# A change to a kernel

A Trainium2 kernel in raw Bass. Each change is traced through the code before it is run; then its result is given, and at the end why.

## The inputs

From the reference program:

~~~python
kernel_name = 'mk_xattn_seq_d2_seqx_r4_a4f9e6'
~~~

The reference program's inputs, by name, type and shape:

~~~text
x: float32 [2, 1024, 256]
ctx_1024: float32 [2, 77, 256]
L0_xattn_Wq: float32 [256, 256]
L0_xattn_bq: float32 [256]
L0_xattn_Wk: float32 [256, 256]
L0_xattn_bk: float32 [256]
L0_xattn_Wv: float32 [256, 256]
L0_xattn_bv: float32 [256]
L1_xattn_sa_in_w: float32 [768, 256]
L1_xattn_sa_in_b: float32 [768]
L1_xattn_sa_out_w: float32 [256, 256]
L1_xattn_sa_out_b: float32 [256]
L1_xattn_ln1_g: float32 [256]
L1_xattn_ln1_b: float32 [256]
L1_xattn_cq_w: float32 [256, 256]
L1_xattn_cq_b: float32 [256]
L1_xattn_ck_w: float32 [256, 256]
L1_xattn_ck_b: float32 [256]
L1_xattn_cv_w: float32 [256, 256]
L1_xattn_cv_b: float32 [256]
L1_xattn_co_w: float32 [256, 256]
L1_xattn_co_b: float32 [256]
L1_xattn_ln2_g: float32 [256]
L1_xattn_ln2_b: float32 [256]
L1_xattn_w1: float32 [1024, 256]
L1_xattn_b1: float32 [1024]
L1_xattn_w2: float32 [256, 1024]
L1_xattn_b2: float32 [256]
L1_xattn_ln3_g: float32 [256]
L1_xattn_ln3_b: float32 [256]
~~~

## The kernel

This version passes the check below. Parts that the changes do not touch are left out, as marked.

~~~python
import itertools
import numpy as np
import concourse.bass as bass
from concourse import mybir
from contextlib import ExitStack
FP32 = mybir.dt.float32
BF16 = mybir.dt.bfloat16
F32R = mybir.dt.float32r
ALU = mybir.AluOpType
ACT = mybir.ActivationFunctionType
AX = mybir.AxisListType
BATCH, SEQ, DIM = 2, 1024, 256
HEADS = 16
HD = DIM // HEADS
CTX = 77
TOK = BATCH * SEQ
FF = 1024
EPS = 1e-5
SCALE = HD ** -0.5
P = 128
KC = DIM // P
NT = TOK // P
BLK = 512
NB = TOK // BLK
TPB = BLK // P
QUAD = 4
NG = BATCH * HEADS // QUAD
HALVES = SEQ // BLK
NQ = NG * HALVES
PARTS = 3
BANDS = [(0, 0), (0, 1), (0, 2), (1, 0), (1, 1), (2, 0)]
SROWS = len(BANDS) * HD
MROWS = SROWS + PARTS
PAIR = QUAD // 2
NHEAD = P // HD
HALF = P // 2
HPARTS = 2
K_BANDS, Q_BANDS = (0, 0, 1), (0, 1, 0)
HROWS = len(K_BANDS) * HD
HMROWS = HROWS + HPARTS
TWO_ONES = float(np.array([0x3F803F80], np.uint32).view(np.float32)[0])
SB = 4
C_BQ0, C_BK0, C_SAQ, C_SAK, C_CQ, C_CK, C_G1, C_B1, C_G2, C_B2, C_G3, C_B3, C_F1 = range(0, 26, 2)
B_V0, B_VS, B_SO, B_CV, B_CO, B_F2 = range(6)
PER = {"proj_q0": 2, "proj_k0": 2, "proj_kc": 2, "vals_c": 4, "t_ln1": 2, "proj_q1": 2,
       "proj_k1": 2, "vals_s": 4, "t_a1": 2, "out_1": 4, "t_ln2": 2, "proj_q2": 2,
       "t_a2": 2, "out_2": 4, "t_ln3": 2, "up": 8, "down": 4}
def block_of(stage, tb, first=0, count=None):
    return [(stage, tb, i) for i in range(first, first + (count or PER[stage]))]
def chunks(i, *stages, tb):
    return [(stage, tb, i) for stage in stages]
def one_in_two(first, work):
    return {first + 2 * n: [w] for n, w in enumerate(work)}
UNDER_A0 = {
    **{n: [("load", n), ("pads", "a1", n)] for n in range(NB)},
    8: [("load", 4), ("load", 5)],
    9: [("x1", 0)],
    10: [("norm", 0, 0), ("x1", 1), ("load", 6), ("load", 7)],
    11: [("norm", 0, 1)] + block_of("t_ln1", 0),
    12: block_of("proj_q1", 0) + block_of("t_ln1", 1),
    13: block_of("proj_k1", 0),
    14: block_of("proj_q1", 1),
    15: block_of("proj_k1", 1),
}
UNDER_A1 = {
    **one_in_two(67, block_of("t_a1", 0) + block_of("out_1", 0) + [("stats", 1, 0)]
                 + block_of("t_a1", 1) + [("norm", 1, 0)] + block_of("out_1", 1) + [("stats", 1, 1)]
                 + block_of("t_ln2", 0) + [("norm", 1, 1)] + chunks(0, "proj_q2", tb=0) + block_of("t_ln2", 1)
                 + chunks(0, "proj_q2", tb=1) + chunks(1, "proj_q2", tb=0) + chunks(1, "proj_q2", tb=1)),
    98: [("pads", "a2", 0), ("keys", "a2")],
    112: [("pads", "a2", 1)],
    114: [("values", "a2", 0)],
    115: [("stack", "a2", 0)],
    118: [("stack", "a2", 1)],
    119: [("max", "a2", 0), ("max", "a2", 1)],
    120: [("max", "a2", 2), ("max", "a2", 3)],
    121: [("max", "a2", 4), ("max", "a2", 5)],
    122: [("rows", "a2", 0), ("max", "a2", 6), ("max", "a2", 7)],
    123: block_of("t_a1", 2) + [("max", "a2", 8), ("max", "a2", 9)],
    124: [("rows", "a2", 1), ("max", "a2", 10), ("max", "a2", 11)] + block_of("out_1", 2, 0, 1),
    125: block_of("out_1", 2, 1, 2),
    126: block_of("out_1", 2, 3, 1) + [("stats", 1, 2)],
    127: [("norm", 1, 2), ("stack", "a2", 2)],
    128: [("stack", "a2", 3)],
    130: block_of("t_ln2", 2),
}
UNDER_A2 = {
    0: block_of("t_a1", 3) + block_of("out_1", 3) + [("stats", 1, 3), ("pads", "a2", 2)],
    1: chunks(0, "proj_q2", tb=2) + [("norm", 1, 3)],
    2: block_of("t_ln2", 3) + chunks(0, "proj_q2", tb=3),
    3: chunks(1, "proj_q2", tb=2) + chunks(1, "proj_q2", tb=3),
    9: block_of("t_a2", 0),
    10: block_of("t_a2", 1) + block_of("out_2", 0, 0, 2),
    11: block_of("out_2", 0, 2, 2) + [("stats", 2, 0)] + block_of("out_2", 1, 0, 2),
    12: block_of("out_2", 1, 2, 2) + [("stats", 2, 1)],
    13: [("norm", 2, 0)],
    14: [("norm", 2, 1)] + block_of("t_ln3", 0),
    15: block_of("t_ln3", 1),
}
CHORES = ("x1", "stats", "norm", "load", "keys", "stack", "pads", "values")
class Attention:
    def __init__(self, index, key_tiles, keys, lead, rows_ahead, rows_at, buffers, banks, under, split_by, lag):
        self.name = f"a{index}"
        self.kt = key_tiles
        self.keys = keys
        self.steps = NQ * key_tiles
        self.last = self.steps + 3
        self.whole = key_tiles > 1
        self.units = TPB * (PAIR * (SEQ // BLK) if self.whole else 1)
# ... lines 110 to 117 left out
        self.before = [("max", self.name, u) for u in range(lead)]
        for q in range(rows_ahead):
            self.before.insert(min((q + 1) * self.units + (4 if self.whole else 2), lead) + q, ("rows", self.name, q))
        self.q0, self.g0, self.t0 = index * NQ, index * NG, 0
    def units_of(self, t):
        n = self.units // self.kt
        return range(self.lead + t * n, min(self.lead + (t + 1) * n, NQ * self.units))
    def side(self, t):
        q, kt = divmod(t, self.kt)
        n = self.units // self.kt
        work = [((i + 1) * QUAD // n - 1, ("max", self.name, u)) for i, u in enumerate(self.units_of(t))]
        if kt == self.rows_at and q + self.rows_ahead < NQ:
            work.append((2, ("rows", self.name, q + self.rows_ahead)))
        if t >= 2 and (t - 2) % self.kt == self.kt - 1 and (t - 2) // self.kt < NQ:
            work.append((3, ("out", self.name, (t - 2) // self.kt)))
        more = [w for w in self.under.get(t, []) if w[0] not in CHORES]
        work += [(min(i, QUAD - 1) if len(more) > 1 else 2, w) for i, w in enumerate(more)]
        return sorted(work, key=lambda w: w[0])
    def stacks_at(self, t):
        at = {g: HALVES * self.kt * (g - self.buffers + 1) for g in range(self.buffers, NG)}
        for k in range(NQ // BATCH * self.kt):
            for w in self.products(k):
                for g in range(QUAD + 2 * w[2], QUAD + 2 * w[2] + 2) if w[0][:5] == "proj_" else []:
                    at[g] = max(at[g], k + self.lag[1])
        return [g for g, k in at.items() if t == k]
    def products(self, t):
        return [w for w in self.under.get(t, []) if w[0] in PER]
    def chores(self, t):
        return [w for w in self.under.get(t, []) if w[0] in CHORES]
A0 = Attention(0, 1, CTX, lead=12, rows_ahead=2, rows_at=0, buffers=4, banks=4, under=UNDER_A0,
               split_by=("pool", "dve"), lag=(0, 1))
A1 = Attention(1, SEQ // P, P, lead=26, rows_ahead=1, rows_at=4, buffers=3, banks=2, under=UNDER_A1,
               split_by=("pool", "pool"), lag=(1, 2))
A2 = Attention(2, 1, CTX, lead=12, rows_ahead=2, rows_at=0, buffers=4, banks=4, under=UNDER_A2,
               split_by=("dve", "dve"), lag=(0, 0))
A1.t0 = A0.steps
A2.t0 = A0.steps + A1.steps
ATT = {att.name: att for att in (A0, A1, A2)}
AFTER_GROUP = {("a1", 1): (A0, 7), ("a1", 2): (A0, 7), ("a2", "keys"): (A1, 5),
               ("a2", 0): (A1, 5), ("a2", 1): (A1, 6), ("a2", 2): (A1, 6), ("a2", 3): (A1, 7)}
BEFORE_A0 = [("proj_k0", 0), ("proj_q0", 0), ("keys", "a0"), ("proj_q0", 1), ("stack", "a0", 0), ("vals_c", 0),
             ("values", "a0", 0), ("stack", "a0", 1), ("proj_q0", 2), ("stack", "a0", 2), ("proj_q0", 3),
             ("side", A0, 0, len(A0.before)), ("stack", "a0", 3)]
BEFORE_A1 = [("stack", "a1", 0), ("vals_s", 0), ("x1", 2), ("vals_s", 1), ("x1", 3),
             ("norm", 0, 2), ("side", A1, 0, 2), ("t_ln1", 2),
             ("norm", 0, 3), ("side", A1, 2, 4), ("t_ln1", 3), ("pads", "a1", NB)]
SPREAD = [(stage, tb, i, 1) for stage, tb in (("proj_q1", 2), ("proj_k1", 2), ("proj_q1", 3), ("proj_k1", 3))
          for i in range(KC)]
BEFORE_A1 += [w for i, chunk in enumerate(SPREAD) for w in (("side", A1, 2 * i + 4, 2 * i + 6), chunk)]
BEFORE_A1 += [("values", "a1", 0), ("proj_kc", 0), ("side", A1, 2 * len(SPREAD) + 4, len(A1.before)), ("stack", "a1", 1),
              ("vals_s", 2), ("vals_s", 3), ("stack", "a1", 2)]
BEFORE_A2 = []
AFTER_A2 = [("t_a2", 2), ("t_a2", 3), ("up", 0), ("out_2", 2), ("out_2", 3), ("norm", 2, 2), ("norm", 2, 3),
            ("up", 1), ("down", 0), ("t_ln3", 2), ("t_ln3", 3), ("up", 2), ("down", 1), ("up", 3),
            ("down", 2), ("down", 3)]
PLAN = [(BEFORE_A0, A0), (BEFORE_A1, A1), (BEFORE_A2, A2), (AFTER_A2, None)]
BOTH_DVE, BOTH_POOL = ("dve", "dve"), ("pool", "pool")
def ring_split_by(stage, tb):
    return BOTH_DVE if stage == "proj_k0" or stage == "proj_q0" and tb < 3 else BOTH_POOL
def last_half(tb):
    return (tb // HALVES) * (NQ // BATCH) + (QUAD - 1) * HALVES + tb % HALVES
def xattn_kernel(nc, xT_d, x_d, cT_d, ident_d, cols_d, rows_d, wq0, wk0, wv0, sa_w, so_w,
                 cqw, ckw, cvw, cow, w1, w2, out):
    q_parts = nc.dram_tensor("q_parts", [2, PARTS, BATCH * DIM, SEQ], BF16).ap()
    q_rows = nc.dram_tensor("q_rows", [BATCH * HEADS, HPARTS * HD, SEQ], FP32).ap()
    k_rows = nc.dram_tensor("k_rows", [BATCH * HEADS, HPARTS * HD, SEQ], FP32).ap()
    c_parts = nc.dram_tensor("c_parts", [2, PARTS, DIM, BATCH * CTX], BF16).ap()
    ctx = ExitStack()
    with ctx:
        def sb(name, shape, dt=FP32):
            return ctx.enter_context(nc.sbuf_tensor(name, shape, dt))
        def sem(name):
            return ctx.enter_context(nc.semaphore(name))
        fm = sb("fm", [P, KC, TOK])
        X = sb("X", [P, NT, DIM])
        A = sb("A", [P, NT, DIM])
        V = sb("V", [P, NG, SEQ // P, QUAD * HD])
        w_1 = V[:, 0:NG // 2].rearrange("p a b c -> p (a b c)").rearrange("p (k f) -> p k f", k=KC)
        w_2 = V[:, NG // 2:NG].rearrange("p a b c -> p (a b c)").rearrange("p (k f) -> p k f", k=FF // P)
        early = sb("early", [P, KC, 10 * DIM])
        w_q0, w_k0, w_v0, w_cq, w_ck, w_cv, w_so = [early[:, :, n * DIM:(n + 1) * DIM] for n in range(7)]
        w_sa = early[:, :, 7 * DIM:10 * DIM]
        w_co = sb("w_co", [P, KC, DIM])
        ctxT = sb("ctxT", [P, KC, BATCH * CTX])
        Vc = sb("Vc", [P, 2, BATCH, DIM])
        stacks = sb("stacks", [P, A1.buffers, 2, PAIR, SEQ], F32R)
        Kst = [stacks[:, n, 0] for n in range(A1.buffers)]
        Qst = [stacks[:, n, 1] for n in range(A1.buffers)]
        def short_stack(tile):
            return tile.bitcast(BF16).rearrange("p (h t) -> p h t", h=QUAD)
        Kb = [short_stack(tile.rearrange("p n t -> p (n t)")) for tile in Kst]
        Qb = [short_stack(tile.rearrange("p n t -> p (n t)")) for tile in Qst]
        Vb = [short_stack(V[:, n * (NG // 2):(n + 1) * (NG // 2)].rearrange("p a b c -> p (a b c)")) for n in range(2)]
        Kc = Kb[2].rearrange("p h t -> p (h t)")[:, 0:HEADS * BATCH * CTX] \
            .rearrange("p (h t) -> p h t", h=HEADS)
        QST = {"a0": [Vb[0], Vb[1], Qb[2], Qb[1]], "a1": Qst, "a2": [Qb[2], Qb[0], Kb[0], Qb[1]]}
# ... lines 214 to 238 left out
        stats = sb("stats", [P, NT, 6])
        mv = sb("mv", [P, NT, 2])
        rstd = sb("rstd", [P, NT])
        nexp = sb("nexp", [P, NT])
        SM = ctx.enter_context(nc.psum_tensor("SM", [P, 4, BLK], FP32))
        ST = ctx.enter_context(nc.psum_tensor("ST", [P, 3, BLK], FP32))
        PV = ctx.enter_context(nc.psum_tensor("PV", [P, BLK], FP32))
        ring = [ST[:, 0, :], ST[:, 1, :], ST[:, 2, :], PV[:, :]]
        def side_bank(att, w):
            n = 4 // att.banks
            k = (PLACE[w] - SIDE_0[att.name]) % att.banks
            return SM[:, k * n:(k + 1) * n, :].rearrange("p n c -> p (n c)")
        def values_of(t):
            b, i = divmod(t, SEQ // P)
            return V[:, b * QUAD:(b + 1) * QUAD, i, :]
        in_k0 = sem("in_k0")
        in_ctx = sem("in_ctx")
        in_ident = sem("in_ident")
        in_xT = [sem(f"in_xT{n}") for n in range(NB)]
        in_x = sem("in_x")
        in_w = sem("in_w")
        in_cols = sem("in_cols")
        in_b = sem("in_b")
        in_ffn = sem("in_ffn")
        ident_ready = sem("ident_ready")
        bias_scaled = sem("bias_scaled")
        pool_step = sem("pool_step")
        pad_ready = sem("pad_ready")
        out_done = sem("out_done")
        mm_ready = sem("mm_ready")
        q32_ready = sem("q32_ready")
        fm_ready = sem("fm_ready")
        v_ready = sem("v_ready")
        x_added = [sem(f"x{n}_added") for n in range(4)]
        hid_ready = sem("hid_ready")
        x1_ready = sem("x1_ready")
        part1_ready = sem("part1_ready")
        part2_ready = sem("part2_ready")
        rest_ready = {"dve": sem("rest_ready_v"), "pool": sem("rest_ready_p")}
        parts_ready = {"dve": sem("parts_ready_v"), "pool": sem("parts_ready_p")}
        parts_stored = [sem(f"parts_stored{n}") for n in range(SB)]
        stat_ready = sem("stat_ready")
        mv_ready = sem("mv_ready")
# ... lines 282 to 296 left out
        vst_ready = sem("vst_ready")
        st_done = sem("st_done")
        exp_done = sem("exp_done")
        pv_done = sem("pv_done")
# ... lines 301 to 305 left out
        BEFORE = {"a1": "a0", "a2": "a1"}
        LAST_CHUNK = {"a0": "proj_q0", "a1": "proj_k1", "a2": "proj_q2"}
        PADS = {"a1": [3, 4, 4], "a2": [5, 6, 6, 7]}
        QP = {"a0": q_parts[0], "a1": q_rows, "a2": q_parts[1]}
        KP = {"a0": c_parts[0], "a1": k_rows, "a2": c_parts[1]}
        VC = {"a0": Vc[:, 0], "a2": Vc[:, 1]}
        SPLITS = {
# ... lines 313 to 319 left out
        BANDED = {"proj_q1": range(HPARTS), "proj_k1": range(HPARTS)}
        GAINS = {"t_ln1": (C_G1, C_B1), "t_ln2": (C_G2, C_B2), "t_ln3": (C_G3, C_B3)}
        READER = {"vals_c": v_ready, "vals_s": v_ready, "out_1": x_added[1], "out_2": x_added[2], "down": x_added[3],
                  "up": hid_ready}
        READ, PLACE, CHUNK, REST, DONE, NTH, CHUNKS = {}, {}, {}, {}, {}, {}, []
        ring_order, counts, SIDE_0, RING_END = [], {}, {}, {}
        def enlist_chunk(w, engines):
            n = CHUNK[w] = len(CHUNK)
            kind = "banded" if w[0] in BANDED else "short"
            NTH[n] = counts[kind] = counts.get(kind, 0) + 1
            CHUNKS.append(w)
            if w[0] in BANDED:
                return
            for at, ready, engine in ((REST, rest_ready, engines[0]), (DONE, parts_ready, engines[1])):
                k = counts[ready[engine].name] = counts.get(ready[engine].name, 0) + 1
                at[n] = (ready[engine], k)
        def enlist_side(att, w):
            PLACE[w] = counts["side"]
            counts["side"] += 1
            READ[w] = (side_read, counts["side"])
            if w[0] in SPLITS:
                enlist_chunk(w, att.split_by)
# ... lines 342 to 364 left out
        def side_in_bank(w):
            return side_done, PLACE[w] + 1
        def input_of(w):
            stage, tb, _i = w
            if stage in GAINS:
                return norm_ready, (int(stage[-1]) - 1) * NT + (tb + 1) * TPB
            if stage in ("t_a1", "t_a2"):
                return READ["out", "a" + stage[-1], last_half(tb)]
            if stage == "proj_q0":
                return in_xT[tb], 32 if tb == 0 else 16
            if stage == "down":
                return hid_ready, (tb + 1) * (FF // P)
            before = {"proj_q1": "t_ln1", "proj_k1": "t_ln1", "vals_s": "t_ln1", "proj_q2": "t_ln2",
                      "out_1": "t_a1", "out_2": "t_a2", "up": "t_ln3"}
            if stage in before:
                return READ[before[stage], tb, KC - 1]
            return (in_k0, 16 * 2) if stage == "proj_k0" else (in_ctx, 16 * 3)
        def width_of(w):
            return BLK if SPLITS[w[0]][4] == "x" else BATCH * CTX
        def stored(eng, w):
            for k in range(SB):
                if CHUNK[w] >= k:
                    eng.wait_ge(*store_of(CHUNK[w] - (CHUNK[w] - k) % SB))
        def store_of(n):
            return parts_stored[n % SB], 16 * sum(len(BANDED.get(w[0], (0,))) for w in CHUNKS[n % SB:n + 1:SB])
        def buffer_free(eng, n):
            if n >= SB:
                eng.wait_ge(*(store_of(n - SB) if CHUNKS[n][0] in BANDED or CHUNKS[n - SB][0] in BANDED else REST[n - SB]))
        def rows_sent(att, q):
            before = {"a0": 0, "a1": 16 * NQ // 2, "a2": 16 * (1 + QUAD) * NQ // 2}[att.name]
            return rows_in[q % 2], before + 16 * (QUAD if att.whole else 1) * (q // 2 + 1)
        def short_of(att, q):
            return q if att is A0 else NQ + q
        block = ctx.enter_context(nc.Block())
        @block.sync
        def _(sp):
            def load(tile, src, done):
                sp.dma_start(tile, src.rearrange("(k p) n -> p k n", p=P)).then_inc(done, 16)
            load(ctxT[:, :, :], cT_d, in_k0)
            load(w_k0[:, :, :], wk0, in_k0)
            load(w_q0[:, :, :], wq0, in_xT[0])
            for tb in range(NB):
                columns = slice(tb * BLK, (tb + 1) * BLK)
                load(fm[:, :, columns], xT_d[:, columns], in_xT[tb])
                if tb == 1:
                    sp.dma_start(bc[:, :, :], rows_d.rearrange("a n -> (a n)").partition_broadcast(P)
                                 .rearrange("p (a n) -> p a n", a=6)).then_inc(in_b, 16)
                    load(w_v0[:, :, :], wv0, in_ctx)
                    load(w_cv[:, :, :], cvw, in_ctx)
                    load(w_ck[:, :, :], ckw, in_ctx)
            def late_load(what):
                if what < NB:
                    tokens = slice(what * TPB, (what + 1) * TPB)
                    sp.dma_start(X[:, tokens, :], x_d.rearrange("(t p) d -> p t d", p=P)[:, tokens, :]) \
                      .then_inc(in_x, 16)
                else:
                    tile, src = ((w_sa, sa_w), (w_so, so_w), (w_cq, cqw), (w_co, cow))[what - NB]
                    load(tile[:, :, :], src, in_w)
            def store_parts(w):
                stage, tb, mc = w
                n, width = CHUNK[w], width_of(w)
                if stage in BANDED:
                    b, c = divmod(tb * BLK, SEQ)
                    dst = SPLITS[stage][5][b * HEADS + mc * NHEAD:b * HEADS + (mc + 1) * NHEAD, :, c:c + width]
                    sp.wait_ge(*READ[w])
                    for part in BANDED[stage]:
                        sp.dma_start(dst[:, part * HD:(part + 1) * HD, :], parts32[:, n % SB, part, :].bitcast(FP32)) \
                          .then_inc(parts_stored[n % SB], 16)
                    return
                if width == BLK:
                    b, c = divmod(tb * BLK, SEQ)
                    dst = SPLITS[stage][5][:, b * DIM + mc * P:b * DIM + (mc + 1) * P, c:c + width]
                else:
                    dst = SPLITS[stage][5][:, mc * P:(mc + 1) * P, :]
                sp.wait_ge(*DONE[n])
                sp.dma_start(dst.rearrange("r p t -> p r t"), split[:, n % SB, :, 0:width]) \
                  .then_inc(parts_stored[n % SB], 16)
            def stack(att, g):
                n = g % att.buffers
                if g >= att.buffers:
                    sp.wait_ge(st_done, (att.t0 + (g - att.buffers + 1) * HALVES * att.kt) * QUAD)
                elif (att.name, g) in AFTER_GROUP:
                    old, last = AFTER_GROUP[att.name, g]
                    sp.wait_ge(st_done, (old.t0 + (last + 1) * HALVES * old.kt) * QUAD)
                if g % 2 == 0:
                    stored(sp, (LAST_CHUNK[att.name], 2 * (g // QUAD) + 1, g % QUAD // 2))
                if att.whole:
                    if g < att.buffers:
                        sp.wait_ge(pad_ready, PADS["a1"][g])
                    heads = slice(g * QUAD, (g + 1) * QUAD)
                    for side in range(2):
                        low = side * HALF
                        sp.dma_start(Qst[n][low + HROWS:low + HMROWS, :, :].rearrange("r n t -> r (n t)")
                                     .rearrange("r (c t) -> r c t", t=P).bitcast(FP32),
                                     zeros[:, :].unsqueeze(1).to_broadcast([HPARTS, PAIR * SEQ // P, P])) \
                          .then_inc(stack_in[att.name][n], 16)
                        both, high = slice(0, HPARTS * HD), slice(0, HD)
                        for tile, src, at in ((Qst[n], q_rows, (0, HPARTS * HD)), (Kst[n], k_rows, (HD, 0))):
                            for rows, first in zip((both, high), at):
                                sp.dma_start(tile[low + first:low + first + rows.stop, :, :].bitcast(FP32),
# ... lines 465 to 473 left out
            def chore(w):
                att = ATT[w[1]] if w[0] in ("keys", "stack") else None
                if w[0] == "keys":
                    if att is A0:
                        stored(sp, ("proj_k0", 0, 1))
                    else:
                        old, last = AFTER_GROUP["a2", "keys"]
                        sp.wait_ge(st_done, (old.t0 + (last + 1) * HALVES * old.kt) * QUAD)
                    for band, (kpart, _qpart) in enumerate(BANDS):
                        sp.dma_start(Kc[band * HD:(band + 1) * HD, :, :],
# ... lines 484 to 502 left out
            def between(stages):
                for stage, tb, *more in stages:
                    if stage == "side":
                        for w in tb.before[more[0]:more[1]]:
                            side(w)
                    elif stage in SPLITS:
                        for w in block_of(stage, tb, *more):
                            store_parts(w)
                    elif stage in CHORES:
                        chore((stage, tb, *more))
            def attention(att):
                for t in range(att.last):
# ... lines 515 to 524 left out
                    for g in att.stacks_at(t):
                        stack(att, g)
            between(BEFORE_A0)
            attention(A0)
            between(BEFORE_A1)
            attention(A1)
            sp.wait_ge(vst_ready, A1.g0 + NG)
            load(w_1, w1, in_ffn)
            load(w_2, w2, in_ffn)
            between(BEFORE_A2)
            attention(A2)
            for t in range(NT):
                sp.wait_ge(x_added[3], t + 1)
                sp.dma_start(out[t * P:(t + 1) * P, :], X[:, t, :]).then_inc(out_done, 16)
            sp.wait_ge(out_done, 16 * NT)
        @block.tensor
        def _(pe):
            mm = nc.tensor.matmul
            BY_TOKEN = {"vals_s": (w_sa, 2 * DIM), "out_1": (w_so, 0), "out_2": (w_co, 0)}
            def product(w, ps):
                stage, tb, i = w
                if i == 0:
                    pe.wait_ge(*input_of(w))
                if w == ("proj_q1", 0, 0):
                    pe.wait_ge(in_w, 16 * 4)
                if stage in SPLITS:
                    weight, w0, *_r = SPLITS[stage]
                    width = width_of(w)
                    src, c0 = (fm, tb * BLK) if width == BLK else (ctxT, 0)
                    for k in range(KC):
                        last = mm(ps[:, 0:width], weight[:, k, w0 + i * P:w0 + (i + 1) * P],
                                  src[:, k, c0:c0 + width], start=(k == 0), stop=(k == KC - 1))
                elif stage[:2] == "t_":
                    for n in range(TPB):
                        last = nc.tensor.transpose(ps[:, n * P:(n + 1) * P],
                                                   A[:, tb * TPB + n, i * P:(i + 1) * P], ident[:, :])
                elif stage in BY_TOKEN:
                    weight, w0 = BY_TOKEN[stage]
                    t0 = (tb * TPB + i) * P
                    for k in range(KC):
                        last = mm(ps[:, 0:DIM], fm[:, k, t0:t0 + P], weight[:, k, w0:w0 + DIM],
                                  start=(k == 0), stop=(k == KC - 1))
                elif stage == "vals_c":
                    weight, b = (w_v0, w_cv)[i // BATCH], i % BATCH
                    for k in range(KC):
                        last = mm(ps[0:CTX, 0:DIM], ctxT[:, k, b * CTX:(b + 1) * CTX], weight[:, k, :],
                                  start=(k == 0), stop=(k == KC - 1))
                elif stage == "up":
                    for k in range(KC):
                        last = mm(ps[:, 0:BLK], w_1[:, k, i * P:(i + 1) * P], fm[:, k, tb * BLK:(tb + 1) * BLK],
                                  start=(k == 0), stop=(k == KC - 1))
                else:
                    for f in range(FF // P):
# ... lines 578 to 580 left out
            def keys_of(att, g, h, kt):
                if att.whole:
                    return Kst[g % att.buffers][h % 2 * HALF:(h % 2 + 1) * HALF, h // 2, kt * P:(kt + 1) * P]
                b, h0 = g // QUAD, (g % QUAD) * QUAD
                return Kc[:, h0 + h, b * CTX:(b + 1) * CTX]
            def side(host, w):
                i, first = PLACE[w], SIDE_0[host.name]
                if i - first >= host.banks:
                    pe.wait_ge(side_read, i - host.banks + 1)
                elif first > 0:
                    pe.wait_ge(side_read, first)
                ps = side_bank(host, w)
                kind = w[0]
                att, which = (ATT[w[1]], w[2]) if kind in ("max", "rows", "out") else (None, None)
                if kind == "max":
                    q, v = divmod(which, att.units)
                    g, j = divmod(q, HALVES)
                    Q = QST[att.name][g % att.buffers]
                    if which == 0 and not att.whole:
                        pe.wait_ge(keys_in, 16 * len(BANDS) * (1 if att is A0 else 2))
                    if v == 0 and j == 0:
                        pe.wait_ge(stack_in[att.name][g % att.buffers],
                                   16 * (10 if att.whole else len(BANDS)) * (g // att.buffers + 1))
                    if att.whole:
# ... lines 605 to 615 left out
                elif kind == "rows":
                    if PLACE[w] < A0.lead + 2:
                        pe.wait_ge(ident_ready, 1)
                    pe.wait_ge(mp_ready, att.q0 + which + 1)
                    if att.whole:
                        last = nc.tensor.transpose(ps[0:TPB * HPARTS * QUAD, 0:P], mp32[:, which % 2, :].bitcast(FP32),
# ... lines 622 to 625 left out
                elif kind == "out":
                    pe.wait_ge(pv_out, att.q0 + which + 1)
                    for n in range(TPB):
                        last = nc.tensor.transpose(ps[:, n * P:(n + 1) * P],
# ... lines 630 to 633 left out
            def between(stages):
                for stage, tb, *more in stages:
                    if stage == "side":
                        for w in tb.before[more[0]:more[1]]:
                            side(tb, w)
                    elif stage in PER:
                        for w in block_of(stage, tb, *more):
                            r = PLACE[w]
                            if r >= len(ring):
                                pe.wait_ge(*READ[ring_order[r - len(ring)]])
                            product(w, ring[r % len(ring)]).then_inc(mm_ready, 1)
            def ring_empty(att):
                for w in ring_order[RING_END[att.name] - len(ring):RING_END[att.name]]:
                    pe.wait_ge(*READ[w])
            def attention(att):
                def scores(t, h):
                    q, kt = divmod(t, att.kt)
                    g, j = divmod(q, HALVES)
                    n = (att.t0 + t) * QUAD + h
                    if kt == 0 and h == 0:
                        pe.wait_ge(*rows_sent(att, q))
                    if n >= 3:
                        pe.wait_ge(exp_done, n - 2)
                    rows, at = (slice(h % 2 * HALF, (h % 2 + 1) * HALF), h // 2) if att.whole else (slice(0, P), h)
                    mm(ST[0:att.keys, n % 3, :], keys_of(att, g, h, kt),
                       QST[att.name][g % att.buffers][rows, at, j * BLK:(j + 1) * BLK], start=True, stop=True) \
                        .then_inc(st_done, 1)
                def values(t, first, count):
                    q, kt = divmod(t, att.kt)
                    g = q // HALVES
                    if kt == 0 and first == 0:
                        pe.wait_ge(vst_ready, att.g0 + g + 1)
                        if att.q0 + q >= 1:
                            pe.wait_ge(pv_out, att.q0 + q)
                    if first == 0:
                        pe.wait_ge(exp_done, (att.t0 + t + 1) * QUAD)
                    queries = slice(first, first + count)
                    for h in range(QUAD):
# ... lines 672 to 675 left out
                ring_empty(att)
                pe.wait_ge(pad_ready, 2)
                for t in range(att.last):
                    work = att.side(t)
# ... lines 680 to 700 left out
            attention(A2)
            pe.wait_ge(in_ffn, 32)
            between(AFTER_A2)
        @block.scalar
        def _(act):
# ... lines 706 to 710 left out
            def first_part(w):
                n, width = CHUNK[w], width_of(w)
                act.wait_ge(*READ[w])
                if n >= SB:
                    act.wait_ge(*store_of(n - SB))
                act_fn(split[:, n % SB, 0, 0:width], q32[:, n % SB, 0:width], ACT.Copy).then_inc(part1_ready, 1)
            def high(w, ps):
                n = CHUNK[w]
                c = SPLITS[w[0]][2] + w[2]
                buffer_free(act, n)
                act_fn(parts32[:, n % SB, 0, :], ps[:, 0:BLK], ACT.Identity, bias=cols[:, c:c + 1]).then_inc(high_ready, 1)
            def second_part(w):
                n, width = CHUNK[w], width_of(w)
                act.wait_ge(*REST[n])
                act_fn(split[:, n % SB, 1, 0:width], r32[:, n % SB, 0:width], ACT.Copy).then_inc(part2_ready, 1)
            def send_rows(w):
                att, q = ATT[w[1]], w[2]
                g, j = divmod(q, HALVES)
                if j == 0 and g < att.buffers:
                    act.wait_ge(pad_ready, 1 if att is A0 else PADS["a2"][g])
                act.wait_ge(*READ[w])
                act.dma_start(QST[att.name][g % att.buffers][SROWS:MROWS, :, j * BLK:(j + 1) * BLK],
                              mrow[:, q % 2, :]).then_inc(rows_in[q % 2], 16)
# ... lines 734 to 769 left out
            def values_out(att, q):
                act.wait_ge(pv_done, att.t0 + (q + 1) * att.kt)
                if q >= 2:
                    act.wait_ge(*side_in_bank(("out", att.name, q - 2)))
                elif att is not A0:
                    act.wait_ge(*side_in_bank(("out", BEFORE[att.name], NQ + q - 2)))
                act_fn(pvT[:, q % 2, :], PV[:, :], ACT.Copy).then_inc(pv_out, 1)
            def attention(att):
                for t in range(att.last):
# ... lines 779 to 781 left out
                    for h in range(QUAD):
                        if t < att.steps:
                            n = (att.t0 + t) * QUAD + h
                            act.wait_ge(st_done, n + 1)
                            act_fn(prob[0:att.keys, t % 2, h, :], ST[0:att.keys, n % 3, :], ACT.Exp,
                                   scale=SCALE if att.whole else 1.0).then_inc(exp_done, 1)
# ... lines 788 to 811 left out
        def _(dve):
            vec = nc.vector
            def groups_of(x):
                return x.rearrange("p (g c) -> p g c", g=QUAD)
            def read_out(w, ps):
# ... lines 817 to 844 left out
                n = {"out_1": 1, "out_2": 2, "down": 3}[stage]
                dve.wait_ge(bias_added, (n - 1) * NB + tb + 1)
                return vec.tensor_tensor(X[:, t, :], ps[:, 0:DIM], X[:, t, :], ALU.add)
            def statistics(n, tb):
                for i in range(TPB):
                    t = tb * TPB + i
                    if n == 0:
                        dve.wait_ge(x1_ready, t + 1)
                    else:
                        dve.wait_ge(*READ[f"out_{n}", tb, i])
                    vec.bn_stats(stats[:, t, :], X[:, t, :]).then_inc(stat_ready, 1)
                for t in range(tb * TPB, (tb + 1) * TPB):
                    dve.wait_ge(stat_ready, n * NT + t + 1)
                    vec.bn_aggr(mv[:, t, :], stats[:, t, :]).then_inc(mv_ready, 1)
            def chore(w):
                if w[0] == "x1":
                    tb = w[1]
                    dve.wait_ge(in_x, 16 * NB)
                    dve.wait_ge(*READ["out", "a0", last_half(tb)])
                    for t in range(tb * TPB, (tb + 1) * TPB):
# ... lines 865 to 868 left out
                elif w[0] == "norm":
                    n, tb = w[1], w[2]
                    dve.wait_ge(rstd_ready, n * NB + tb + 1)
                    for t in range(tb * TPB, (tb + 1) * TPB):
                        vec.tensor_scalar(A[:, t, :], X[:, t, :], mv[:, t, 0:1], rstd[:, t:t + 1],
# ... lines 874 to 921 left out
            def rest(w):
                n, width = CHUNK[w], width_of(w)
                dve.wait_ge(part1_ready, NTH[n])
                vec.tensor_tensor(r32[:, n % SB, 0:width], q32[:, n % SB, 0:width],
                                  split[:, n % SB, 0, 0:width], ALU.subtract).then_inc(REST[n][0], 1)
            def third_part(w):
                n, width = CHUNK[w], width_of(w)
                dve.wait_ge(part2_ready, NTH[n])
                vec.tensor_tensor(split[:, n % SB, 2, 0:width], r32[:, n % SB, 0:width],
                                  split[:, n % SB, 1, 0:width], ALU.subtract).then_inc(DONE[n][0], 1)
            def between(stages):
                for stage, tb, *more in stages:
# ... lines 934 to 938 left out
                    elif stage in BANDED:
                        for w in block_of(stage, tb, *more):
                            dve.wait_ge(mm_ready, PLACE[w] + 1)
                            read_out(w, ring[PLACE[w] % len(ring)]).then_inc(low_ready, 1)
                    elif stage in SPLITS:
                        if ring_split_by(stage, tb) == BOTH_DVE:
# ... lines 945 to 948 left out
                    elif stage in READER and stage != "up":
                        for w in block_of(stage, tb, *more):
                            dve.wait_ge(mm_ready, PLACE[w] + 1)
                            read_out(w, ring[PLACE[w] % len(ring)]).then_inc(READ[w][0], 1)
                        if stage in ("out_1", "out_2"):
                            statistics(int(stage[-1]), tb)
            def attention(att):
                for t in range(att.last):
                    for _slot, w in att.side(t):
                        side(att, w)
                    for w in att.chores(t):
                        chore(w)
                    for w in att.products(t - att.lag[0]):
                        if w[0] in SPLITS and w[0] not in BANDED and att.split_by[0] == "dve":
                            rest(w)
                    for w in att.products(t - att.lag[1]):
                        if w[0] in SPLITS and w[0] not in BANDED and att.split_by[1] == "dve":
                            third_part(w)
# ... lines 967 to 972 left out
            between(BEFORE_A0)
            attention(A0)
            between(BEFORE_A1)
            attention(A1)
            between(BEFORE_A2)
            attention(A2)
            between(AFTER_A2)
        @block.gpsimd
        def _(pool):
            gp = nc.gpsimd
            steps = [0]
            used = [0]
            def step(ins):
                ins.then_inc(pool_step, 1)
                steps[0] += 1
                pool.wait_ge(pool_step, steps[0])
            def space():
                used[0] += 1
                return gp.memset(spacer[:, used[0]:used[0] + 1], 0.0)
            def pad(tile, first, value):
                step(gp.memset(tile[first:first + 32].bitcast(FP32), value))
            def padded():
                step(space())
                space().then_inc(pad_ready, 1)
                step(space())
            for tile in QST["a0"]:
                pad(tile, SROWS, 0.0)
            pad(Kst[2], SROWS, TWO_ONES)
            step(gp.memset(zeros[:, :], 0.0))
            padded()
            step(gp.memset(Vst[:, :, :, :, :], 0.0))
            step(gp.memset(Vst[:, :, :, :, HD:HD + 1], 1.0))
            step(gp.memset(prob[64:P, :, :, :], 0.0))
            step(gp.memset(nexp[:, :], -0.5))
            padded()
            def stationary(att, g):
                if g >= 2:
                    pool.wait_ge(pv_done, att.t0 + (g - 1) * HALVES * att.kt)
                elif att is not A0:
                    old = ATT[BEFORE[att.name]]
                    pool.wait_ge(pv_done, old.t0 + (NG - 1 + g) * HALVES * old.kt)
                    if att is A2:
                        step(space())
                        step(gp.memset(Vst[64:P, g % 2, 0, :, :], 0.0))
                        step(gp.memset(Vst[0:CTX, g % 2, 0, :, HD:HD + 1], 1.0))
                if att is A0 and g == 0:
                    pool.wait_ge(v_ready, PER["vals_c"])
                if att.whole:
                    if g % QUAD == 0:
                        pool.wait_ge(*READ["vals_s", 2 * (g // QUAD) + 1, TPB - 1])
                    gp.tensor_copy(Vst[:, g % 2, :, :, 0:HD], V[:, g].rearrange("p k (h d) -> p k h d", h=QUAD)) \
                        .then_inc(vst_ready, 1)
                else:
                    b, h0 = g // QUAD, (g % QUAD) * QUAD
                    src = VC[att.name][0:CTX, b, h0 * HD:(h0 + QUAD) * HD]
                    gp.tensor_copy(Vst[0:CTX, g % 2, 0, :, 0:HD], src.rearrange("p (h d) -> p h d", h=QUAD)) \
                        .then_inc(vst_ready, 1)
            def pads(att, part):
                step(space())
                if att is A1:
                    if part < 2:
                        pad(Kst[part], 32, 1.0)
                        pad(Kst[part], SROWS, 1.0)
                    elif part == 2:
                        pad(Qst[0], 32, 0.0)
                        pad(Qst[0], SROWS, 0.0)
                        padded()
                    elif part == NB:
                        pool.wait_ge(st_done, A0.steps * QUAD)
                        pad(Qst[1], 32, 0.0)
                        pad(Qst[2], 32, 0.0)
                        pad(Kst[2], 32, 1.0)
                        pad(Kst[2], SROWS, 1.0)
                        padded()
                    step(space())
                    return
                pool.wait_ge(st_done, (att.t0 - (2 - part) * HALVES * A1.kt) * QUAD)
                if part == 0:
                    pad(Kst[2], SROWS, TWO_ONES)
                    pad(Qst[2], SROWS, 0.0)
                elif part == 1:
                    pad(Qst[0], SROWS, 0.0)
                    pad(Kst[0], SROWS, 0.0)
                else:
                    pad(Qst[1], SROWS, 0.0)
                padded()
            def side(w):
                if w[0] != "max" or w[2] % ATT[w[1]].units != ATT[w[1]].units - 1:
                    return
                q = w[2] // ATT[w[1]].units
                n = ATT[w[1]].q0 + q
                pool.wait_ge(*READ[w])
                if q >= 2:
                    pool.wait_ge(*side_in_bank(("rows", w[1], q - 2)))
                elif w[1] in BEFORE:
                    pool.wait_ge(*side_in_bank(("rows", BEFORE[w[1]], NQ + q - 2)))
                if w[1] == "a1":
                    pool.wait_ge(max_ready, q + 1)
                    a, m = na[:, q % 2], mp32[:, q % 2].rearrange("p (c r i) -> p c r i", c=QUAD, r=HPARTS)
                    gp.tensor_copy(m[:, :, 0, :], a).then_inc(mp_high, 1)
                    pool.wait_ge(mp_high, q + 1)
                    gp.tensor_tensor(m[:, :, 1, :], a, m[:, :, 0, :].bitcast(FP32), ALU.subtract).then_inc(mp_ready, 1)
                    return
                n = short_of(ATT[w[1]], q)
                a, r, m = nm[:, q % 2], nr[:, q % 2], mp[:, q % 2]
                gp.tensor_copy(m[:, :, 0, :], a).then_inc(mp_p1, 1)
                pool.wait_ge(mp_p1, n + 1)
                gp.tensor_tensor(r, a, m[:, :, 0, :], ALU.subtract).then_inc(mp_r1, 1)
                pool.wait_ge(mp_r1, n + 1)
                gp.tensor_copy(m[:, :, 1, :], r).then_inc(mp_p2, 1)
                pool.wait_ge(mp_p2, n + 1)
                gp.tensor_tensor(m[:, :, 2, :], r, m[:, :, 1, :], ALU.subtract).then_inc(mp_ready, 1)
            def rsqrt(n, tb):
                pool.wait_ge(mv_ready, n * NT + (tb + 1) * TPB)
                a = rstd[:, tb * TPB:(tb + 1) * TPB]
                gp.tensor_scalar(a, mv[:, tb * TPB:(tb + 1) * TPB, 1], EPS, None, ALU.add).then_inc(var_ready, 1)
                pool.wait_ge(var_ready, n * NB + tb + 1)
                gp.tensor_tensor(a, a, nexp[:, 0:TPB], ALU.pow).then_inc(rstd_ready, 1)
            def add_bias(n, tb):
                pool.wait_ge(norm_ready, n * NT + (tb + 1) * TPB)
                for t in range(tb * TPB, (tb + 1) * TPB):
                    ins = gp.tensor_tensor(X[:, t, :], X[:, t, :], bc[:, (B_SO, B_CO, B_F2)[n], :], ALU.add)
                ins.then_inc(bias_added, 1)
            def rest(w):
                n, width = CHUNK[w], width_of(w)
                pool.wait_ge(part1_ready, NTH[n])
                gp.tensor_tensor(r32[:, n % SB, 0:width], q32[:, n % SB, 0:width],
                                 split[:, n % SB, 0, 0:width], ALU.subtract).then_inc(REST[n][0], 1)
            def third_part(w):
                n, width = CHUNK[w], width_of(w)
                pool.wait_ge(part2_ready, NTH[n])
                gp.tensor_tensor(split[:, n % SB, 2, 0:width], r32[:, n % SB, 0:width],
                                 split[:, n % SB, 1, 0:width], ALU.subtract).then_inc(DONE[n][0], 1)
            def chore(w):
                if w[0] == "pads":
                    pads(ATT[w[1]], w[2])
                elif w[0] == "values":
                    stationary(ATT[w[1]], w[2])
                elif w[0] in ("x1", "stats"):
                    rsqrt(0 if w[0] == "x1" else w[1], w[-1])
# ... lines 1113 to 1153 left out
def kernel(**inputs):
# ... lines 1155 to 1176 left out
    for name, a in arrays:
        a = _np.ascontiguousarray(a)
        feeds[f"in_{name}"] = a
        args.append(nc.dram_tensor(f"in_{name}", a.shape, _mybir.dt.from_np(a.dtype), kind="ExternalInput").ap())
    args.append(nc.dram_tensor("out_0", (TOK, DIM), _mybir.dt.float32, kind="ExternalOutput").ap())
# ... lines 1182 to 1185 left out
~~~

## The check

Each version is built for the chip and then run in the instruction-level simulator with its race detector on. The run must end, and the outputs must be finite and agree with the reference within bounds. A version can fail by a data race, a semaphore race, a deadlock, NaN or inf, wrong values, a read of memory that it has not written, or a refusal by the build. The simulator fills memory that was never written with NaN and refuses most reads of bytes that still belong to an earlier tile.

## Change 1, to the kernel above

~~~diff
--- before.py
+++ after.py
@@ -52,21 +52,23 @@
 def one_in_two(first, work):
     return {first + 2 * n: [w] for n, w in enumerate(work)}
 UNDER_A0 = {
-    **{n: [("load", n), ("pads", "a1", n)] for n in range(NB)},
-    8: [("load", 4), ("load", 5)],
-    9: [("x1", 0)],
-    10: [("norm", 0, 0), ("x1", 1), ("load", 6), ("load", 7)],
-    11: [("norm", 0, 1)] + block_of("t_ln1", 0),
-    12: block_of("proj_q1", 0) + block_of("t_ln1", 1),
-    13: block_of("proj_k1", 0),
-    14: block_of("proj_q1", 1),
-    15: block_of("proj_k1", 1),
+    **{n: [("load", n)] for n in range(NB)},
+    5: [("load", NB)],
+    8: [("x1", 0)],
+    9: [("norm", 0, 0), ("x1", 1)],
+    10: [("norm", 0, 1)] + block_of("t_ln1", 0),
+    11: chunks(0, "proj_q1", "proj_k1", tb=0) + block_of("t_ln1", 1),
+    12: chunks(0, "proj_q1", "proj_k1", tb=1) + [("stack", "a1", 0)],
+    13: chunks(1, "proj_q1", "proj_k1", tb=0),
+    14: chunks(1, "proj_q1", "proj_k1", tb=1),
 }
 UNDER_A1 = {
     **one_in_two(67, block_of("t_a1", 0) + block_of("out_1", 0) + [("stats", 1, 0)]
                  + block_of("t_a1", 1) + [("norm", 1, 0)] + block_of("out_1", 1) + [("stats", 1, 1)]
                  + block_of("t_ln2", 0) + [("norm", 1, 1)] + chunks(0, "proj_q2", tb=0) + block_of("t_ln2", 1)
                  + chunks(0, "proj_q2", tb=1) + chunks(1, "proj_q2", tb=0) + chunks(1, "proj_q2", tb=1)),
+    **{20 + i: [("load", NB + 1 + i)] for i in range(3)},
+    **{40 + 2 * i: [("proj_kc", 0, i)] for i in range(KC)},
     98: [("pads", "a2", 0), ("keys", "a2")],
     112: [("pads", "a2", 1)],
     114: [("values", "a2", 0)],
@@ -158,14 +160,15 @@
 BEFORE_A0 = [("proj_k0", 0), ("proj_q0", 0), ("keys", "a0"), ("proj_q0", 1), ("stack", "a0", 0), ("vals_c", 0),
              ("values", "a0", 0), ("stack", "a0", 1), ("proj_q0", 2), ("stack", "a0", 2), ("proj_q0", 3),
              ("side", A0, 0, len(A0.before)), ("stack", "a0", 3)]
-BEFORE_A1 = [("stack", "a1", 0), ("vals_s", 0), ("x1", 2), ("vals_s", 1), ("x1", 3),
+BEFORE_A1 = [("pads", "a1", 0), ("stack", "a1", 1), ("vals_s", 0), ("x1", 2), ("vals_s", 1), ("x1", 3),
              ("norm", 0, 2), ("side", A1, 0, 2), ("t_ln1", 2),
-             ("norm", 0, 3), ("side", A1, 2, 4), ("t_ln1", 3), ("pads", "a1", NB)]
+             ("norm", 0, 3), ("side", A1, 2, 4), ("t_ln1", 3)]
 SPREAD = [(stage, tb, i, 1) for stage, tb in (("proj_q1", 2), ("proj_k1", 2), ("proj_q1", 3), ("proj_k1", 3))
           for i in range(KC)]
-BEFORE_A1 += [w for i, chunk in enumerate(SPREAD) for w in (("side", A1, 2 * i + 4, 2 * i + 6), chunk)]
-BEFORE_A1 += [("values", "a1", 0), ("proj_kc", 0), ("side", A1, 2 * len(SPREAD) + 4, len(A1.before)), ("stack", "a1", 1),
-              ("vals_s", 2), ("vals_s", 3), ("stack", "a1", 2)]
+SPREAD += [("vals_s", tb, i, 2) for tb in (2, 3) for i in range(0, TPB, 2)]
+BEFORE_A1 += [w for i, chunk in enumerate(SPREAD)
+              for w in (("side", A1, 2 * i + 4, 2 * i + 6 if chunk[0] != "vals_s" or i + 1 < len(SPREAD) else len(A1.before)), chunk)]
+BEFORE_A1 += [("stack", "a1", 2)]
 BEFORE_A2 = []
 AFTER_A2 = [("t_a2", 2), ("t_a2", 3), ("up", 0), ("out_2", 2), ("out_2", 3), ("norm", 2, 2), ("norm", 2, 3),
             ("up", 1), ("down", 0), ("t_ln3", 2), ("t_ln3", 3), ("up", 2), ("down", 1), ("up", 3),
@@ -257,6 +260,7 @@
         in_xT = [sem(f"in_xT{n}") for n in range(NB)]
         in_x = sem("in_x")
         in_w = sem("in_w")
+        in_sa = sem("in_sa")
         in_cols = sem("in_cols")
         in_b = sem("in_b")
         in_ffn = sem("in_ffn")
@@ -419,7 +423,7 @@
                       .then_inc(in_x, 16)
                 else:
                     tile, src = ((w_sa, sa_w), (w_so, so_w), (w_cq, cqw), (w_co, cow))[what - NB]
-                    load(tile[:, :, :], src, in_w)
+                    load(tile[:, :, :], src, in_sa if what == NB else in_w)
             def store_parts(w):
                 stage, tb, mc = w
                 n, width = CHUNK[w], width_of(w)
@@ -546,7 +550,9 @@
                 if i == 0:
                     pe.wait_ge(*input_of(w))
                 if w == ("proj_q1", 0, 0):
-                    pe.wait_ge(in_w, 16 * 4)
+                    pe.wait_ge(in_sa, 16)
+                if w == ("out_1", 0, 0):
+                    pe.wait_ge(in_w, 16 * 3)
                 if stage in SPLITS:
                     weight, w0, *_r = SPLITS[stage]
                     width = width_of(w)
@@ -1005,6 +1011,10 @@
             step(gp.memset(prob[64:P, :, :, :], 0.0))
             step(gp.memset(nexp[:, :], -0.5))
             padded()
+            for tile, value in ((Kst[0], 1.0), (Qst[0], 0.0), (Kst[1], 1.0)):
+                pad(tile, 32, value)
+                pad(tile, SROWS, value)
+            padded()
             def stationary(att, g):
                 if g >= 2:
                     pool.wait_ge(pv_done, att.t0 + (g - 1) * HALVES * att.kt)
@@ -1030,21 +1040,12 @@
             def pads(att, part):
                 step(space())
                 if att is A1:
-                    if part < 2:
-                        pad(Kst[part], 32, 1.0)
-                        pad(Kst[part], SROWS, 1.0)
-                    elif part == 2:
-                        pad(Qst[0], 32, 0.0)
-                        pad(Qst[0], SROWS, 0.0)
-                        padded()
-                    elif part == NB:
-                        pool.wait_ge(st_done, A0.steps * QUAD)
-                        pad(Qst[1], 32, 0.0)
-                        pad(Qst[2], 32, 0.0)
-                        pad(Kst[2], 32, 1.0)
-                        pad(Kst[2], SROWS, 1.0)
-                        padded()
-                    step(space())
+                    pool.wait_ge(st_done, A0.steps * QUAD)
+                    pad(Qst[1], 32, 0.0)
+                    pad(Qst[2], 32, 0.0)
+                    pad(Kst[2], 32, 1.0)
+                    pad(Kst[2], SROWS, 1.0)
+                    padded()
                     return
                 pool.wait_ge(st_done, (att.t0 - (2 - part) * HALVES * A1.kt) * QUAD)
                 if part == 0:
~~~

### Trace

1. The diff, in order.
 - `UNDER_A0`: the `("pads","a1",n)` chores go. `("load",4)` moves to t=5 and loads 5 to 7 leave. `x1`, `norm` and `t_ln1` come a step earlier. `proj_q1`/`proj_k1` are interleaved by chunk, and `("stack","a1",0)` lands at t=12.
 - `UNDER_A1`: loads 5, 6, 7 at t=20..22; `proj_kc` chunks at t=40 and 42 (SM banks, `split` slots, `c_parts[1]`).
 - `BEFORE_A1`/`SPREAD`: pads first, stack 1 early, `vals_s` 2 and 3 spread in pairs. The old tail with `("values","a1",0)`, `("proj_kc",0)` and the final side range is replaced.
 - `in_sa`: a new semaphore for `w_sa`. `in_w` now counts three loads.
 - Pool: pads of `Kst[0]`, `Qst[0]`, `Kst[1]` move to the prelude, and `pads` for A1 has one body.

2. Do the pad counts still match `PADS = {"a1": [3, 4, 4], "a2": [5, 6, 6, 7]}`? The prelude's `padded()` calls give 1, 2, and the new one gives 3. The A1 pads give 4 and the three A2 parts give 5, 6, 7. Stack 0 needs 3 and stacks 1 and 2 need 4, so the counts agree.

3. Does A0 use the tiles padded early? `QST["a0"]` is `Vb[0], Vb[1], Qb[2], Qb[1]`, and `Kc` lies in `Kb[2]`. `Kst[0]`, `Qst[0]` and `Kst[1]` are outside these. The later pads on `Qst[1]`, `Qst[2]`, `Kst[2]` wait on `st_done >= A0.steps * QUAD` = 64. The memsets start at 32 or 96, each on 32 partitions. Closed.

4. Chunk numbers: `proj_k0` 0,1 and `proj_q0` 2..9. Then t=11 gives 10 and 11 (i=0, tb 0), t=12 gives 12 and 13 (i=0, tb 1), t=13 gives 14 and 15, t=14 gives 16 and 17. Stack 0 calls `stored(sp, ("proj_k1", 1, 0))`, which is chunk 13 and covers 10..13, exactly heads 0..7 over 1024 positions. Stack 2 names chunk 17. The data dependence is complete.

5. Is the stack at t=12 issued by SP after SP's own store of chunk 13? The order of stores and chores in SP's `attention` is left out. If the chore came first, SP would wait on its own later DMA. This stays open.

6. `x1` at t=8 needs `last_half(0)` = 6, whose `out` has (t-2) = 6, so t=8. DVE runs `side` before `chore`, so it is available. `x1` 1 needs out 7 at t=9, also available. `norm` 0 at t=9 needs the Pool `rsqrt` of t=8. These close.

7. Weights: `proj_q1` waits on `in_sa` 16, and `vals_s` follows it on the same queue. `out_1` waits on `in_w` 48 = three loads, issued by SP at A1 t=20..22, while `out_1` (0,0) sits at t=71. `proj_q2` and `out_2` come later on PE. Closed. The new semaphore is one more against the 256 on the core that the overview page of the Trainium skill gives, of which some are reserved; the total cannot be formed.

8. `proj_kc` under A1 alters `stacks_at`, because its name begins with `proj_`. For w[2]=0 at k=40, `at[4]` = max(32, 42) = 42 and `at[5]` stays 48. For w[2]=1 at k=42, `at[6]` = 64 and `at[7]` = 80. Group 4's first max unit is 128, reached when 26 + 2t = 128, t=51. Stack 4 at 42 precedes it. The `keys` chore at t=98 prints no wait on the `c_parts[1]` store, before or after the change; the printed lines do not settle it.

9. `SPREAD` has 8 + 4 = 12 entries. Side ranges are 0..2, 2..4, then 4..6 through i=10 as 24..26, and i=11 as 26..`len(A1.before)` = 27 (26 max, one rows). All units are emitted once. `("vals_s", 2, 0, 2)` unpacks into `block_of` properly.

10. Who issues `stationary(A1, 0)` now? The only caller in the printed code is `elif w[0] == "values": stationary(ATT[w[1]], w[2])`. Group 0 was entered for each attention by a list item: `("values","a0",0)` in `BEFORE_A0`, `("values","a2",0)` at A1 t=114, and `("values","a1",0)` in the removed tail. The new `BEFORE_A1` has no such item, nor do `UNDER_A0` or `UNDER_A1`. The calls for later groups must be in Pool's left-out `attention`. The explicit group 0 items and exact thresholds indicate that those calls begin at g=1; a hidden g=0 call would have made one extra increment before.

11. Count `vst_ready`. A0 contributes 8. PE waits `vst_ready, att.g0 + g + 1`, which is 9 for A1 group 0. Without group 0's copy, the ninth increment is `stationary(A1, 1)`. If Pool gets that far, PE multiplies group 0 with `Vst[:, 0]`, last filled by A0's group 6: wrong values in the attention.

12. Follow the shift. PE group 1 needs 10, now group 2's copy, which waits `pv_done` for A1's first 16 steps, that is group 0; logically possible, but only if Pool's placement of that call does not itself need later side work from PE. Middle: PE group 4 needs 13 = group 5's copy, waiting on group 3. Last: group 7 needs 16, now A2's group 0 copy, a Pool chore at t=114, while PE's first values of group 7 belong to step 112 and are needed near t=114. Each wait borrows the next group's increment, so any Pool step ahead of that increment that needs work placed after PE's block closes a cycle.

13. Suppose no such cycle closes in A1. The total at the end is 8 + 7 + 8 = 23. PE's A2 group 7 waits for 16 + 7 + 1 = 24, which nobody posts. PE stops there, `AFTER_A2` never runs, and SP waits for ever on `x_added[3]`. This hang holds on every schedule.

14. Is a race met before it? In the shifted pattern, PE group g waits on copy g+1, which implies copy g, and copy g+2 waits for group g's `pv_done`; `Vst` slots stay ordered. Copy 1 lacks the `vals_s` wait, held by `if g % QUAD == 0`, but Pool has waited on `mv_ready` for x1 3, produced on DVE after `vals_s` 0 and 1. That wait covers them, so copy 1 meets no race here.

15. Weighing: the missing `("values","a1",0)` is the certain fault. Wrong values would need the run to end, and the semaphore is one increment short, so it does not. The order of the t=12 stack points to the same kind of failure. The forecast is a hang with PE waiting on `vst_ready`, on the reading that Pool's unseen loop does not supply group 0.

Verdict before the run: it deadlocks (chance of passing: 7 in 100).

### Result

The version deadlocked.

~~~text
DeadlockException: Deadlock detected!
simulate(): machine quiescent with 9 timeline(s) still parked — deadlock:
  Core 0: PE waits for PL, PL waits for ACT, ACT waits for PE.
  Core 0: PE is stuck at I-4456 (EventSemaphore, just before kernel.py:678): vst_ready (Sem156) is 15 and must be >= 16. PL I-10205 (TensorCopy, kernel.py:1038) would add 1, but comes 7 instructions after I-10191, where PL is stuck; 7 more instructions would add to it.
  Core 0: PL is stuck at I-10191 (TensorTensor, kernel.py:1105): part2_ready (Sem129) is 14 and must be >= 15. ACT I-7458 (Activation, kernel.py:731) would add 1, but comes 2 instructions after I-7454, where ACT is stuck; 5 more instructions would add to it.
  Core 0: ACT is stuck at I-7454 (Activation, kernel.py:792): st_done (Sem157) is 518 and must be >= 519. PE I-4462 (Matmult, kernel.py:664) would add 1, but comes 5 instructions after I-4456, where PE is stuck; 121 more instructions would add to it.
  Core 0: DVE is stuck at I-9172 (EventSemaphore, just before kernel.py:833): side_done (Sem144) is 410 and must be >= 411. PE I-4467 (Matmult, kernel.py:561) would add 1, but comes 8 instructions after I-4456, where PE is stuck; 139 more instructions would add to it.
  Core 0: SP is stuck at I-412 (DMACopy, kernel.py:444): parts_ready_p (Sem133) is 6 and must be >= 7. PL I
~~~

## Trying a fix

Steps 10 to 12 found this fault: `BEFORE_A1` lost `("values", "a1", 0)`. PE waits for `vst_ready` 16 and sees 15; Pool, before its next `TensorCopy`, waits for `part2_ready` 15 behind ACT, which waits for PE's `st_done` 519. Group 0's copy must return.

~~~diff
--- before.py
+++ after.py
@@ -169,5 +169,5 @@
 BEFORE_A1 += [w for i, chunk in enumerate(SPREAD)
               for w in (("side", A1, 2 * i + 4, 2 * i + 6 if chunk[0] != "vals_s" or i + 1 < len(SPREAD) else len(A1.before)), chunk)]
-BEFORE_A1 += [("stack", "a1", 2)]
+BEFORE_A1 += [("values", "a1", 0), ("stack", "a1", 2)]
 BEFORE_A2 = []
 AFTER_A2 = [("t_a2", 2), ("t_a2", 3), ("up", 0), ("out_2", 2), ("out_2", 3), ("norm", 2, 2), ("norm", 2, 3),
~~~

Group 0's copy supplies the ninth `vst_ready`, so each group waits for its own copy and A2's last wait reaches 24. Its own waits, `pv_done` 14 and the last `vals_s` 1 read, are met by work placed earlier, so no new cycle arises. The remaining risk is a fault behind the deadlock: the moved `proj_kc` stores and the `keys` read without a printed store wait, or wrong values in the unseen loops. The restored pairing outweighs it. Chance of passing: 84 in 100.

The patched version passed the check.

The run confirms that group 0's copy was what was missing, and the patch cures the fault: a single list item, with no wait added beyond those of the copy itself and the rest of the change kept. By the waits of the copy itself, the item could stand anywhere in `BEFORE_A1` after `("vals_s", 1)`; only the place shown was run. The pass met neither risk that the forecast named; it reports nothing on the `keys` read of `c_parts[1]`, whose store wait is not printed. The patched version was not run on a chip.

## Why change 1 failed

The rule is from the code: `vst_ready` is cumulative and must rise once per group, since PE waits for `att.g0 + g + 1`. Before the change the item in the tail of `BEFORE_A1` supplied group 0's increment. A chip would hang too, since the wait cannot be satisfied; before that, group 0 multiplied `Vst[:, 0]` as A0's group 6 left it.

The trace in hindsight. The forecast was right. Step 10 decided it, and step 12 named the very wait: group 7, threshold 16, A2's group 0 copy at t=114. Steps 11 and 13 recount correctly: ninth increment from group 1, 23 against 24. The run stopped at step 12's place, so step 13's was never reached.

False: step 15, "The order of the t=12 stack points to the same kind of failure". `st_done` 518 is 64 + 454, so PE was inside A1's t=113 and that stack had not blocked; step 5 had left it open.

Step 10's claim that Pool's unseen loop starts at g=1 was an inference, borne out by the count of 15 and by the patched version's pass. No race on copy 1 was reported; the patched version puts group 0's `vals_s` wait ahead of that copy again.

To carry over. When a work list that several engines walk is rewritten, compare old and new lists item by item, and for each dropped item recount the cumulative semaphore it feeds against every later threshold.
